# A change to a kernel

A Trainium2 kernel in raw Bass. Each change is traced through the code before it is run; then its result is given, and at the end why.

## The inputs

From the reference program:

~~~python
kernel_name = 'mk_decoder_postln_d2_seqx_r2_49fa31'
~~~

The reference program's inputs, by name, type and shape:

~~~text
x: float32 [2, 2048, 512]
ctx_1024: float32 [2, 77, 512]
L0_attn_A: float32 [512, 16, 16]
L0_attn_Bp: float32 [512, 16]
L0_attn_Cp: float32 [512, 16]
L0_attn_Dp: float32 [512]
L0_attn_Wg: float32 [512, 512]
L0_attn_bg: float32 [512]
L0_attn_gamma: float32 [512]
L0_attn_beta: float32 [512]
L0_xattn_Wk: float32 [512, 512]
L0_xattn_Wv: float32 [512, 512]
L0_xattn_bv: float32 [512]
L0_xattn_Wq: float32 [512, 512]
L0_xattn_bq: float32 [512]
L0_xattn_Wo: float32 [512, 512]
L0_xattn_bo: float32 [512]
L0_ffn_w_gate: float32 [1536, 512]
L0_ffn_w_up: float32 [1536, 512]
L0_ffn_w_down: float32 [512, 1536]
L1_attn_in_proj_w: float32 [2048, 512]
L1_attn_conv_w: float32 [1024, 1, 4]
L1_attn_conv_b: float32 [1024]
L1_attn_x_proj_w: float32 [33, 1024]
L1_attn_dt_proj_w: float32 [1024, 1]
L1_attn_dt_proj_b: float32 [1024]
L1_attn_A_log: float32 [16]
L1_attn_D: float32 [1024]
L1_attn_out_proj_w: float32 [512, 1024]
L1_attn_ln_g: float32 [1024]
L1_attn_ln_b: float32 [1024]
L1_xattn_Wq: float32 [512, 512]
L1_xattn_bq: float32 [512]
L1_xattn_Wk: float32 [512, 512]
L1_xattn_bk: float32 [512]
L1_xattn_Wv: float32 [512, 512]
L1_xattn_bv: float32 [512]
L1_xattn_Wo: float32 [512, 512]
L1_xattn_bo: float32 [512]
L1_ffn_rhs: float32 [512, 512]
~~~

## The kernel

This version passes the check below. Parts that the changes do not touch are left out, as marked.

~~~python
from contextlib import ExitStack
import numpy as np
import concourse.bass as bass
from concourse import mybir
ALU = mybir.AluOpType
ACT = mybir.ActivationFunctionType
AX = mybir.AxisListType
F32 = mybir.dt.float32
BF16 = mybir.dt.bfloat16
B, L, D = 2, 2048, 512
T = B * L
P = 128
# ... lines 13 to 16 left out
G = D // CH
# ... lines 18 to 20 left out
GB = 4
SQ = 10
LV = 7
class Scope:
    def __init__(self, nc, ctx, stage):
        self.nc, self.ctx, self.stage, self.sems = nc, ctx, stage, []
        ctx.callback(self.close)
    def start(self):
        for sem in self.sems:
            self.nc.gpsimd.sem_inc(sem)
        self.nc.all_engine_barrier()
    def close(self):
        if self.sems:
            self.nc.clear_and_free_semaphores(self.sems)
            self.nc.all_engine_barrier()
    def sb(self, name, shape, dt=F32):
        return self.ctx.enter_context(self.nc.sbuf_tensor(f"{self.stage}_{name}", shape, dt))
    def ps(self, name, shape, dt=F32):
        return self.ctx.enter_context(self.nc.psum_tensor(f"{self.stage}_{name}", shape, dt))
    def sem(self, name):
        self.sems.append(self.nc.alloc_semaphore(name=f"{self.stage}_{name}"))
        return self.sems[-1]
def gate_stage(nc, x_t, wg_t, bg, xgp):
    NT = 512
    with ExitStack() as ctx:
        s = Scope(nc, ctx, "gate")
        w = s.sb("w", [P, KD, D])
        bias = s.sb("bias", [P, KD])
        x = s.sb("x", [P, 2, KD, NT])
        g = s.sb("g", [P, 2, KD, NT])
        xg = s.sb("xg", [P, KD, TAU, CW])
        ps = s.ps("ps", [P, 2, KD, NT])
        w_in, x_in, x_free = s.sem("w_in"), [s.sem("x_in0"), s.sem("x_in1")], s.sem("x_free")
        mm, gated, prod, stored = s.sem("mm"), s.sem("gated"), s.sem("prod"), s.sem("stored")
        s.start()
        block = ctx.enter_context(nc.Block())
        x_v = x_t.rearrange("(k p) t -> p k t", p=P)
        @block.sync
        def _(sp):
            sp.dma_start(w[:], wg_t.rearrange("(k p) e -> p k e", p=P)).then_inc(w_in, 16)
            sp.dma_start(bias[:], bg).then_inc(w_in, 16)
            with sp.Fori(0, T // NT // 2) as i:
                for u in range(2):
                    sp.wait_ge(prod, 1 + i * (2 * KD))
                    sp.dma_start(x[:, u], x_v[:, :, bass.ds(i * 2 * NT + u * NT, NT)]).then_inc(x_in[u], 16)
            for k in range(KD):
                sp.wait_ge(prod, 1 + T // NT * KD)
                sp.dma_start(xgp.rearrange("(k p) t j -> k p t j", p=P)[k], xg[:, k]).then_inc(stored, 16)
            sp.wait_ge(stored, 1 + 16 * KD)
        @block.tensor
        def _(pe):
            pe.wait_ge(w_in, 33)
            with pe.Fori(0, T // NT // 2) as i:
                for u in range(2):
                    pe.wait_ge(x_in[u], 1 + i * 16 + 16)
                    pe.wait_ge(gated, 1 + i * (2 * KD))
                    for e in range(KD):
                        for k in range(KD):
                            last = nc.tensor.matmul(ps[:, u, e], w[:, k, e * P:(e + 1) * P], x[:, u, k],
                                                    start=(k == 0), stop=(k == KD - 1))
                        last.then_inc(mm, 1)
        @block.scalar
        def _(act):
            act.wait_ge(w_in, 33)
            with act.Fori(0, T // NT // 2) as i:
                for u in range(2):
                    act.wait_ge(prod, 1 + i * (2 * KD))
                    for e in range(KD):
                        act.wait_ge(mm, 1 + i * (2 * KD) + (u * KD + e + 1))
                        nc.scalar.activation(g[:, u, e], ps[:, u, e], ACT.Sigmoid,
                                             bias=bias[:, e:e + 1]).then_inc(gated, 1)
        @block.vector
        def _(dve):
            with dve.Fori(0, T // NT // 2) as i:
                for u in range(2):
                    dve.wait_ge(x_in[u], 1 + i * 16 + 16)
                    for e in range(KD):
                        dve.wait_ge(gated, 1 + i * (2 * KD) + (u * KD + e + 1))
                        o = xg[:, e, :, bass.ds(i * 64 + u * 32, NT // TAU)]
                        nc.vector.tensor_tensor(o, x[:, u, e].rearrange("p (j t) -> p t j", t=TAU),
                                                g[:, u, e].rearrange("p (j t) -> p t j", t=TAU),
                                                ALU.mult).then_inc(prod, 1)
def expand(eng, out, packed, mask):
    n = packed.shape[1]
    return eng.tensor_tensor(out.rearrange("p g (c m) -> p g c m", m=16),
                             packed.unsqueeze(2).broadcast_to([P, n, CH, 16]),
# ... lines 107 to 133 stand in the diff
        E1 = 2 * 4 + (SQ - 4)
        E2 = 2 * 5 + (SQ - 5)
        STORES = 3 + GB
        @block.sync
        def _(sp):
            sp.dma_start(msk[:], mask).then_inc(cst, 16)
# ... lines 140 to 156 stand in the diff
                    sp.dma_start(bc_d[bass.ds(hb, 1), :, :, 0:16].rearrange("a p g m -> (a p) g m"), r1[:, u, :, 0:16]).then_inc(out_d, 16)
                    sp.dma_start(bc_d[bass.ds(hb, 1), :, :, 16:32].rearrange("a p g m -> (a p) g m"), r2[:, u, :, 17:33]).then_inc(out_d, 16)
                    sp.wait_ge(h_ok[u], 1 + i * 2 + 2)
                    for g in range(GB):
                        sp.dma_start(hp_d[bass.ds(hb * (GB * CH) + g * CH, CH), TAU:2 * TAU], hd[:, u, g:g + 1],
                                     allow_slow_non_contiguous=True).then_inc(out_d, 16)
            n = 1 + HB * STORES
            sp.wait_ge(out_d, 1 + 16 * n)
            for t in range(TAU):
                sp.dma_start(tpk_d.rearrange("g (c t) k -> (g c) t k", t=TAU)[:, t], hp_d[:, TAU - t:2 * TAU - t]).then_inc(out_d, 16)
            sp.wait_ge(out_d, 1 + 16 * (n + TAU))
        def cur_p(u, m):
            return r2[:, u, :, 0:16] if m <= 3 else pws[:, u, m - 4]
        @block.gpsimd
# ... lines 171 to 191 stand in the diff
                            pe.wait_ge(ev1[u], 1 + i * E1 + (2 * m if m <= 4 else 8 + (m - 4)))
                            pe.wait_ge(ev2[u], 1 + i * E2 + (2 * m if m <= 5 else 10 + (m - 5)))
                        for g in range(GB):
                            n = 2 ** m if m < 4 else 0
                            nc.tensor.matmul(ps1[:, u, g, 0:16 + n], pbd[:, u, g], r1[:, u, g, 16 - n:32], start=True, stop=True)
                            rhs = r2[:, u, g, 0:16 + n] if m <= 3 else pws[:, u, m - 4, g]
                            last = nc.tensor.matmul(ps2[:, u, g, 0:16 + n], tbd[:, u, g], rhs, start=True, stop=True)
# ... lines 199 to 215 stand in the diff
                        if n:
                            nc.scalar.copy(r1[:, u, :, 16 - 2 * n:16 - n], ps1[:, u, :, 0:n]).then_inc(ev1[u], 1)
                        nc.scalar.copy(r1[:, u, :, 16:32], ps1[:, u, :, n:n + 16]).then_inc(ev1[u], 1)
# ... lines 219 to 228 stand in the diff
                            n = 2 ** k if k < 4 else 0
                            if n:
                                nc.vector.tensor_copy(r2[:, u, :, 16 + n:16 + 2 * n], ps2[:, u, :, 16:16 + n]).then_inc(ev2[u], 1)
                            if k == 4:
                                nc.vector.tensor_copy(r2[:, u, :, 32:33], ps2[:, u, :, 16:17]).then_inc(ev2[u], 1)
                            p_next = r2[:, u, :, 0:16] if k < 3 else pws[:, u, k - 3]
                            nc.vector.tensor_copy(p_next, ps2[:, u, :, 0:16]).then_inc(ev2[u], 1)
                        if m < SQ:
# ... lines 237 to 245 stand in the diff
    HB = G // GB
    with ExitStack() as ctx:
        s = Scope(nc, ctx, "ssm")
        msk, idn = s.sb("msk", [P, P]), s.sb("idn", [P, P])
        U = s.sb("U", [P, 2, GB, CW])
        pw = s.sb("pw", [P, 2, LV, GB, 16])
        bc = s.sb("bc", [P, 2, GB, 32])
        tpk = s.sb("tpk", [P, 2, GB, 16])
        bd = s.sb("bd", [P, 2, 2, GB, P])
        tb = s.sb("tb", [P, 2, GB, P])
        ob = s.sb("ob", [P, 2, GB, P])
        rg = s.sb("rg", [P, 2, GB, P])
        S = s.sb("S", [P, 2, GB, CW])
        Y = s.sb("Y", [P, 2, GB, CW])
        psa = s.ps("psa", [P, 2, GB, CW])
        psb = s.ps("psb", [P, 2, GB, CW])
        cst = s.sem("cst")
        loaded, stored, bdr, tob, trd, rgd, vmm, sev, kmm, kad, ymm, yev = [
            [s.sem(f"{n}{u}") for u in range(2)] for n in
            ("loaded", "stored", "bdr", "tob", "trd", "rgd", "vmm", "sev", "kmm", "kad", "ymm", "yev")]
        s.start()
        block = ctx.enter_context(nc.Block())
        xv = xgp.rearrange("(h g c) t j -> h (c t) g j", g=GB, c=CH)
        yv = ygp.rearrange("(h g c) t j -> h (c t) g j", g=GB, c=CH)
        xv = xgp.rearrange("(h g c) t j -> h g (c t) j", g=GB, c=CH)
        yv = ygp.rearrange("(h g c) t j -> h g (c t) j", g=GB, c=CH)
        LD = 3 + GB
        @block.sync
        def _(sp):
            sp.dma_start(msk[:], mask).then_inc(cst, 16)
            sp.dma_start(idn[:], ident).then_inc(cst, 16)
            with sp.Fori(0, HB // 2) as i:
                for u in range(2):
                    hb = i * 2 + u
                    sp.wait_ge(ymm[u], 1 + i)
                    sp.dma_start(bc[:, u], bc_d[bass.ds(hb, 1)].rearrange("a p g m -> (a p) g m")).then_inc(loaded[u], 16)
                    for g in range(GB):
                        sp.dma_start(U[:, u, g], xv[bass.ds(hb, 1), g].rearrange("a p j -> (a p) j")).then_inc(loaded[u], 16)
                    sp.dma_start(pw[:, u], pw_d[bass.ds(hb, 1)].rearrange("a p l g m -> (a p) l g m")).then_inc(loaded[u], 16)
                    sp.dma_start(tpk[:, u], tpk_d[bass.ds(hb * GB, GB)].rearrange("g p k -> p g k")).then_inc(loaded[u], 16)
        @block.scalar
        def _(act):
            with act.Fori(0, HB // 2) as i:
                for u in range(2):
                    act.wait_ge(trd[u], 1 + i + 1)
                    nc.scalar.copy(rg[:, u], psa[:, u, :, 0:P]).then_inc(rgd[u], 1)
                for u in range(2):
                    act.wait_ge(vmm[u], 1 + i + 1)
                    nc.scalar.copy(S[:, u], psa[:, u]).then_inc(sev[u], 1)
                for u in range(2):
                    act.wait_ge(ymm[u], 1 + i + 1)
                    act.wait_ge(stored[u], 1 + i * (16 * GB))
                    nc.scalar.copy(Y[:, u], psa[:, u]).then_inc(yev[u], 1)
                    act.wait_ge(yev[u], 1 + i + 1)
                    for g in range(GB):
                        act.dma_start(yv[bass.ds(i * 2 + u, 1), g].rearrange("a p j -> (a p) j"), Y[:, u, g]).then_inc(stored[u], 16)
            for u in range(2):
                act.wait_ge(stored[u], 1 + HB // 2 * 16 * GB)
        @block.gpsimd
        def _(pool):
            pool.wait_ge(cst, 33)
            with pool.Fori(0, HB // 2) as i:
                for u in range(2):
                    pool.wait_ge(loaded[u], 1 + i * (LD * 16) + LD * 16)
                    pool.wait_ge(kmm[u], 1 + i * LV)
                    expand(nc.gpsimd, bd[:, u, 1], bc[:, u, :, 0:16], msk[:]).then_inc(bdr[u], 1)
                    expand(nc.gpsimd, bd[:, u, 0], pw[:, u, 0], msk[:]).then_inc(bdr[u], 1)
                for l in range(1, LV):
                    for u in range(2):
                        if l == 1:
                            pool.wait_ge(trd[u], 1 + i + 1)
                        else:
                            pool.wait_ge(kmm[u], 1 + i * LV + l - 1)
                        expand(nc.gpsimd, bd[:, u, l % 2], pw[:, u, l], msk[:]).then_inc(bdr[u], 1)
        @block.vector
        def _(dve):
            dve.wait_ge(cst, 33)
            with dve.Fori(0, HB // 2) as i:
                for u in range(2):
                    dve.wait_ge(loaded[u], 1 + i * (LD * 16) + LD * 16)
                    dve.wait_ge(ymm[u], 1 + i)
                    expand(nc.vector, tb[:, u], tpk[:, u], msk[:]).then_inc(tob[u], 1)
                    expand(nc.vector, ob[:, u], bc[:, u, :, 16:32], msk[:]).then_inc(tob[u], 1)
                for l in range(LV):
                    for u in range(2):
# ... lines 331 to 333 left out
                        dve.wait_ge(kmm[u], 1 + i * LV + l + 1)
                        if l:
                            dve.wait_ge(kad[u], 1 + i * LV + l)
                        sv = S[:, u].rearrange("p g (b j) -> p g b j", b=B)[:, :, :, sh:]
                        kv = psb[:, u].rearrange("p g (b j) -> p g b j", b=B)[:, :, :, sh:]
                        nc.vector.tensor_tensor(sv, sv, kv, ALU.add).then_inc(kad[u], 1)
        @block.tensor
        def _(pe):
            pe.wait_ge(cst, 33)
            with pe.Fori(0, HB // 2) as i:
                for u in range(2):
                    pe.wait_ge(bdr[u], 1 + i * (LV + 1) + 1)
# ... lines 346 to 349 left out
                for u in range(2):
                    pe.wait_ge(rgd[u], 1 + i + 1)
                    pe.wait_ge(loaded[u], 1 + i * (LD * 16) + LD * 16)
# ... lines 353 to 355 left out
                for l in range(LV):
                    for u in range(2):
                        sh = 1 << l
                        pe.wait_ge(bdr[u], 1 + i * (LV + 1) + l + 2)
                        if l == 0:
                            pe.wait_ge(sev[u], 1 + i + 1)
                        pe.wait_ge(kad[u], 1 + i * LV + l)
# ... lines 363 to 367 left out
                for u in range(2):
                    pe.wait_ge(tob[u], 1 + i * 2 + 2)
                    pe.wait_ge(kad[u], 1 + i * LV + LV)
# ... lines 371 to 376 left out
def context_stage(nc, ctx_t, w, rows, keep, ident):
    with ExitStack() as ctx:
# ... lines 379 to 388 left out
        ps = s.ps("ps", [P, 8, 512])
        ld, ones, mm, ev = s.sem("ld"), s.sem("ones"), s.sem("mm"), s.sem("ev")
# ... lines 391 to 452 left out
class Norms:
    def __init__(self, s, name, parts=1):
# ... lines 455 to 459 left out
        self.stats, self.seen, self.aggr, self.root, self.rstd = [
            s.sem(f"{name}_{n}") for n in ("stats", "seen", "aggr", "root", "rstd")]
# ... lines 462 to 474 left out
def attn0_stage(nc, ygp, x_d, gamma, beta, bo, ident, keep, x2_d, amax_d):
    SC = float(D) ** -0.5
    with ExitStack() as ctx:
# ... lines 478 to 496 left out
        q = {n: s.sem(n) for n in names}
# ... lines 498 to 520 left out
        def _(pool):
# ... lines 522 to 524 left out
            with pool.Fori(0, NI) as i:
# ... lines 526 to 528 left out
                for u in range(NU):
                    pool.wait_ge(q["agm"], 1 + i * NU + u + 1)
                    nc.gpsimd.tensor_tensor(a[:, u], a[:, u], bt[:], ALU.add).then_inc(q["abt"], 1)
# ... lines 532 to 586 left out
        def _(dve):
            with dve.Fori(0, NI) as i:
# ... lines 589 to 596 left out
                for u in range(NU):
                    dve.wait_ge(q["abt"], 1 + i * NU + u + 1)
                    dve.wait_ge(q["xin"], 1 + i * (NU * 16) + NU * 16)
                    nc.vector.tensor_tensor(a[:, u], a[:, u], x[:, u], ALU.add).then_inc(q["sum"], 1)
# ... lines 601 to 616 left out
                for u in range(NU):
                    dve.wait_ge(q["vo"], 1 + i * NU + u + 1)
                    nc.vector.tensor_tensor(x1[:, u], big[:, u], x1[:, u], ALU.add).then_inc(q["res"], 1)
# ... lines 620 to 632 left out
TB = 512
def weights_stage(nc, w_up, w_gate, w_down, ident, upT, gateT, downT):
    with ExitStack() as ctx:
# ... lines 636 to 640 left out
        ps = s.ps("ps", [P, 4, 512])
        ld = [s.sem("ld0"), s.sem("ld1")]
        idl, mx, sk, iv, t1, t2, t3, tr, ev = [s.sem(n) for n in ("idl", "mx", "sk", "iv", "t1", "t2", "t3", "tr", "ev")]
# ... lines 644 to 657 left out
        def _(dve):
            for n in range(len(tiles)):
# ... lines 660 to 670 left out
                nc.vector.tensor_scalar(w[:, b], w[:, b], MAGIC, MAGIC, ALU.add, ALU.subtract).then_inc(t2, 1)
# ... lines 672 to 696 left out
class Scale:
    def __init__(self, s, name, n, keep):
# ... lines 699 to 701 left out
        self.ld, self.col, self.red, self.chain, self.ok = [s.sem(f"{name}_{n}") for n in ("ld", "col", "red", "chain", "ok")]
# ... lines 703 to 721 left out
def up_gate_stage(nc, scx, x2_d, amx_d, ident, upT, gateT, up_d, gate_d, amu_d, amg_d):
    with ExitStack() as ctx:
# ... lines 724 to 732 left out
        ps = s.ps("ps", [P, 6, TB])
        cst, xin, qa, qb, trd, tev, mm, ev, mxd, am_out = [s.sem(n) for n in ("cst", "xin", "qa", "qb", "trd", "tev", "mm", "ev", "mxd", "am_out")]
        st = [s.sem(f"st{n}") for n in range(NO)]
# ... lines 736 to 764 left out
        def _(dve):
            xs.dve_part(nc, dve)
            dve.wait_ge(xs.ok, 2)
            with dve.Fori(0, NB // 2) as i:
                dve.wait_ge(xin, 1 + i * 32 + 32)
                for v in range(2):
                    nc.vector.tensor_scalar(x[:, v], x[:, v], xs.mul, MAGIC, ALU.mult, ALU.add).then_inc(qa, 1)
# ... lines 772 to 821 left out
def gate_chain_stage(nc, scx, gate_d, amg_d, g2_d, am2_d):
    NB = 4
    with ExitStack() as ctx:
# ... lines 825 to 829 left out
        seen = s.sem("seen")
        gin, a1, a2, sg, b1, b2, pr, mxd, st = [s.sem(n) for n in ("gin", "a1", "a2", "sg", "b1", "b2", "pr", "mxd", "st")]
# ... lines 832 to 851 left out
        def _(pool):
            gs.pool_part(nc, pool)
            with pool.Fori(0, NI) as i:
                for u in range(NB):
                    pool.wait_ge(sg, 1 + i * NB + u + 1)
                    pool.sem_inc(seen)
                    nc.gpsimd.tensor_scalar(z[:, u], z[:, u], 65536.0, MAGIC, ALU.mult, ALU.add).then_inc(b1, 1)
# ... lines 859 to 866 left out
        def _(dve):
            gs.dve_part(nc, dve)
            dve.wait_ge(gs.ok, 2)
            with dve.Fori(0, NI) as i:
                for u in range(NB):
                    dve.wait_ge(gin, 1 + i * (NB * 16) + NB * 16)
                    nc.vector.tensor_scalar(g[:, u], g[:, u], gs.mul, MAGIC, ALU.mult, ALU.add).then_inc(a1, 1)
# ... lines 874 to 883 left out
def product_stage(nc, scx, g2_d, up_d, am2_d, amu_d, o_d, amo_d):
    NB = 4
    with ExitStack() as ctx:
# ... lines 887 to 893 left out
        seen = s.sem("seen")
        un, gin, zin, a1, a2, b1, b2, pr, mxd, st = [s.sem(n) for n in ("un", "gin", "zin", "a1", "a2", "b1", "b2", "pr", "mxd", "st")]
# ... lines 896 to 917 left out
        def _(pool):
# ... lines 919 to 921 left out
            with pool.Fori(0, NI) as i:
                for u in range(NB):
                    pool.wait_ge(zin, 1 + i * (NB * 16) + NB * 16)
                    pool.sem_inc(seen)
                    nc.gpsimd.tensor_scalar(z[:, u], z[:, u], us.mul, MAGIC, ALU.mult, ALU.add).then_inc(b1, 1)
        @block.vector
        def _(dve):
# ... lines 929 to 933 left out
            with dve.Fori(0, NI) as i:
                for u in range(NB):
                    dve.wait_ge(gin, 1 + i * (NB * 16) + NB * 16)
                    nc.vector.tensor_scalar(g[:, u], g[:, u], s2.mul, MAGIC, ALU.mult, ALU.add).then_inc(a1, 1)
# ... lines 938 to 944 left out
def down_stage(nc, scx, o_d, amo_d, downT, x2_d, x3_d):
    with ExitStack() as ctx:
# ... lines 947 to 954 left out
        ps = s.ps("ps", [P, NU, D])
        nn = Norms(s, "nn")
        un, st0, oin, xin, a1, a2, mm, res, yok, st = [s.sem(n) for n in ("un", "set", "oin", "xin", "a1", "a2", "mm", "res", "yok", "st")]
# ... lines 958 to 976 left out
        def _(dve):
# ... lines 978 to 981 left out
            with dve.Fori(0, NI) as i:
                dve.wait_ge(oin, 1 + i * 16 + 16)
                dve.wait_ge(mm, 1 + i * NU)
                nc.vector.tensor_scalar(q[:], o[:], os_.mul, MAGIC, ALU.mult, ALU.add).then_inc(a1, 1)
# ... lines 986 to 988 left out
                for u in range(NU):
                    dve.wait_ge(mm, 1 + i * NU + u + 1)
                    dve.wait_ge(yok, 1 + i * NU)
                    nc.vector.scalar_tensor_tensor(out=x[:, u], in0=ps[:, u], scalar=os_.s, in1=x[:, u], op0=ALU.mult, op1=ALU.add).then_inc(res, 1)
# ... lines 993 to 1016 left out
def dram(nc, name, shape, dt=F32):
    return nc.dram_tensor(name, shape, dt, kind="Internal").ap()
# ... lines 1019 to 1034 left out
NS = 16
NX = 2 * NS + 1
def inner_stage(nc, x3_d, ident, win_t, conv_w, conv_b, xp_t, xdt, dtw, dtb, a_log, sel_b, keepA, u_d, z_d, dt_d, w_d, xd_d, viol):
    with ExitStack() as ctx:
# ... lines 1039 to 1045 left out
        al = s.sb("al", [P, NS])
# ... lines 1047 to 1054 left out
        V, R, W = s.sb("V", [P, CB, TB]), s.sb("R", [P, CB, TB]), s.sb("W", [P, CB, TB])
# ... lines 1056 to 1062 left out
        ps = s.ps("ps", [P, 4, TB])
# ... lines 1064 to 1067 left out
        q = {n: s.sem(n) for n in names}
        zst = [s.sem(f"zst{n}") for n in range(NZ)]
# ... lines 1070 to 1246 left out
        def _(pool):
            def part(m, v):
# ... lines 1249 to 1251 left out
                for c in range(CB):
                    pool.wait_ge(q["dsum"], 1 + m * CB + c + 1)
                    nc.gpsimd.tensor_tensor(V[:, c], V[:, c], R[:, c], ALU.add).then_inc(q["dadd"], 1)
# ... lines 1255 to 1259 left out
        def _(dve):
# ... lines 1261 to 1275 left out
            def conv(n, c):
# ... lines 1277 to 1279 left out
                nc.vector.tensor_scalar(a, xi[:, c, 3:], cw[:, c, 3:4], cb[:, c:c + 1], ALU.mult, ALU.add).then_inc(q["cvc"], 1)
                for k in range(3):
                    dve.wait_ge(q["cvc"], 1 + n * (3 * CB) + 3 * c + k + 1)
                    o = nc.vector.scalar_tensor_tensor(out=a, in0=xi[:, c, k:k + TB], scalar=cw[:, c, k:k + 1], in1=a, op0=ALU.mult, op1=ALU.add)
# ... lines 1284 to 1288 left out
            def softplus_in(m):
                for c in range(CB):
# ... lines 1291 to 1294 left out
                    nc.vector.tensor_scalar(V[:, c], pd[:], wd[:, c:c + 1], bd[:, c:c + 1], ALU.mult, ALU.add).then_inc(q["vok"], 1)
# ... lines 1296 to 1298 left out
            def one_plus(m):
                for c in range(CB):
# ... lines 1301 to 1303 left out
                    nc.vector.tensor_scalar(W[:, c], R[:, c], 1.0, 1.0, ALU.add, ALU.subtract).then_inc(q["w1"], 1)
            def dts(m):
                for c in range(CB):
                    dve.wait_ge(q["ln"], 1 + m * CB + c + 1)
                    nc.vector.scalar_tensor_tensor(out=V[:, c], in0=V[:, c], scalar=0.0, in1=W[:, c], op0=ALU.max, op1=ALU.add).then_inc(q["dsum"], 1)
# ... lines 1309 to 1311 left out
            def bounds(m):
                for c in range(CB):
# ... lines 1314 to 1319 left out
                    nc.vector.tensor_tensor_scan(R[:, c], R[:, c], bnd[:, c % 2], hm[:, c:c + 1], ALU.mult, ALU.add).then_inc(q["bs"], 1)
# ... lines 1321 to 1347 left out
SH = NS // 2
EXP_LOW = 2.0611536224385579e-09
def scan_stage(nc, keepA, viol, ident, dt_d, w_d, xd_d, y_d):
# ... lines 1351 to 1353 left out
    with ExitStack() as ctx:
# ... lines 1355 to 1362 left out
        hc = s.sb("hc", [P, CB, NS])
        tmp = s.sb("tmp", [P, SH])
        fl, fa, fi = s.sb("fl", [P, 1]), s.sb("fa", [P, 1]), s.sb("fi", [P, 1], I32)
        ps = s.ps("ps", [P, CB, TC])
        names = ("cst", "f1", "f2", "f3", "ex", "db", "fx", "sn", "sv", "hcm", "mm", "yev", "z0", "seen", "sseen")
        q = {n: s.sem(n) for n in names}
        bin_ = [s.sem(f"bin{h}") for h in range(2)]
        din = [s.sem(f"din{n}") for n in range(ND)]
        yst = [s.sem(f"yst{n}") for n in range(2)]
# ... lines 1372 to 1376 left out
        def _(sp):
            sp.dma_start(idn[:], ident).then_inc(q["cst"], 16)
            with sp.Fori(0, NCH) as i:
                cols = bass.ds(i * TC, TC)
                for k in range(U):
                    h, c = divmod(k, CB)
                    if c == 0:
# ... lines 1384 to 1386 left out
                        sp.dma_start(Cm[:, h], xd_d[1 + NS + h * SH:1 + NS + (h + 1) * SH, cols].partition_broadcast(P)).then_inc(bin_[h], 16)
# ... lines 1388 to 1453 left out
        def _(dve):
# ... lines 1455 to 1462 left out
            with dve.Fori(0, B) as b:
# ... lines 1464 to 1466 left out
              with dve.Fori(0, NCH // B) as r:
                i = b * (NCH // B) + r
                for k in range(U):
# ... lines 1470 to 1475 left out
                    with dve.If(flag == 0):
                        nc.vector.tensor_tensor(tmp[:].unsqueeze(2), a[:, :, 0:1], carry, ALU.mult).then_inc(q["fx"], 1)
                        dve.drain()
                        nc.vector.tensor_tensor(x[:, :, 0:1], x[:, :, 0:1], tmp[:].unsqueeze(2), ALU.add)
                        nc.vector.memset(a[:, :, 0:1], 0.0)
                        dve.drain()
                        nc.vector.tensor_tensor_scan(x.rearrange("p s t -> p (s t)"), a.rearrange("p s t -> p (s t)"), x.rearrange("p s t -> p (s t)"), 0.0, ALU.mult, ALU.add)
                    with dve.If(flag == 1):
# ... lines 1484 to 1488 left out
                        nc.vector.tensor_tensor(x[:, :, 0:1], x[:, :, 0:1], tmp[:].unsqueeze(2), ALU.add)
                        dve.drain()
                        nc.vector.tensor_scalar(x[:, :, 0:1], x[:, :, 0:1], 100.0, -100.0, ALU.min, ALU.max)
                        with dve.Fori(1, TC) as t:
# ... lines 1493 to 1495 left out
                            nc.vector.tensor_tensor(x[:, :, bass.ds(t, 1)], x[:, :, bass.ds(t, 1)], tmp[:].unsqueeze(2), ALU.add)
# ... lines 1497 to 1502 left out
def outer_stage(nc, ln_g, ln_b, skip, wout_t, y_d, u_d, z_d, x3_d, x4_d):
    with ExitStack() as ctx:
        s = Scope(nc, ctx, "ou")
        mean = s.sb("mean", [P, P])
        gc, bc, dc = s.sb("gc", [P, CB]), s.sb("bc", [P, CB]), s.sb("dc", [P, CB])
        wo = s.sb("wo", [P, CB, D])
        eps = s.sb("eps", [P, 1])
        y, sq, z = s.sb("y", [P, 2, CB, TB]), s.sb("sq", [P, CB, TB]), s.sb("z", [P, CB, TB])
# ... lines 1511 to 1517 left out
        q = {n: s.sem(n) for n in names}
# ... lines 1519 to 1525 left out
        def _(sp):
            for t, v in ((gc, ln_g), (bc, ln_b), (dc, skip), (wo, wout_t.rearrange("(k p) e -> p k e", p=P))):
# ... lines 1528 to 1552 left out
        def _(pe):
# ... lines 1554 to 1561 left out
            with pe.Fori(0, NB // 2) as i:
                for v in range(2):
# ... lines 1564 to 1569 left out
                    for k in range(CB):
                        pe.wait_ge(q["sqd"], 1 + n * CB + k + 1)
                        last = nc.tensor.matmul(pm[:, 1], mean[:], sq[:, k], start=(k == 0), stop=(k == CB - 1))
# ... lines 1573 to 1575 left out
        def _(act):
            act.wait_ge(q["cst"], 1 + 16 * 6)
            with act.Fori(0, NB // 2) as i:
                for v in range(2):
# ... lines 1580 to 1582 left out
                    for c in range(CB):
                        nc.scalar.activation(sq[:, c], y[:, v, c], ACT.Square).then_inc(q["sqd"], 1)
# ... lines 1585 to 1587 left out
                    for c in range(CB):
                        nc.scalar.activation(y[:, v, c], y[:, v, c], ACT.Identity, bias=bc[:, c:c + 1], scale=gc[:, c:c + 1]).then_inc(q["gb"], 1)
# ... lines 1590 to 1594 left out
        def _(dve):
            with dve.Fori(0, NB // 2) as i:
                for v in range(2):
# ... lines 1598 to 1605 left out
                    for c in range(CB):
                        dve.wait_ge(q["uin"], 1 + n * 16 + 16)
                        dve.wait_ge(q["gb"], 1 + n * CB + c + 1)
                        nc.vector.scalar_tensor_tensor(out=y[:, v, c], in0=u[:, c], scalar=dc[:, c:c + 1], in1=y[:, v, c], op0=ALU.mult, op1=ALU.add).then_inc(q["du"], 1)
                    for a in range(NU):
                        dve.wait_ge(q["om"], 1 + n * NU + a + 1)
                        dve.wait_ge(q["xin"], 1 + n * 16 + 16)
                        nc.vector.tensor_tensor(x[:, a], po[:, a], x[:, a], ALU.add).then_inc(q["res"], 1)
# ... lines 1614 to 1621 left out
def final_stage(nc, x4_d, ident, wq, bq, wo_, bo, rhs_t, keep, out_d):
    SC = 1.0 / float(np.sqrt(np.float32(HD)))
    HPB = 4
    with ExitStack() as ctx:
# ... lines 1626 to 1648 left out
        q = {n: s.sem(n) for n in names}
# ... lines 1650 to 1653 left out
        orr = out_d.rearrange("(n a p) d -> n p a d", a=NU, p=P)
# ... lines 1655 to 1770 left out
        def _(dve):
# ... lines 1772 to 1778 left out
            for e in range(KD):
                nc.vector.tensor_scalar(rt[:, e], rt[:, e], ri[:, e:e + 1], MAGIC, ALU.mult, ALU.add).then_inc(q["w2"], 1)
# ... lines 1781 to 1786 left out
            with dve.Fori(0, NB) as i:
                for a in range(NU):
# ... lines 1789 to 1800 left out
                    nc.vector.tensor_reduce(sm[:, a % 2], pr[:, a % 2], AX.X, ALU.add).then_inc(q["smo"], 1)
# ... lines 1802 to 1808 left out
                for a in range(NU):
                    dve.wait_ge(q["om"], 1 + i * NU + a + 1)
                    nc.vector.tensor_tensor(x[:, a], big[:, a], x[:, a], ALU.add).then_inc(q["res"], 1)
# ... lines 1812 to 1825 left out
                for a in range(NU):
                    nc.vector.tensor_scalar(q5[:, a], at[:, a], li[:, a:a + 1], MAGIC, ALU.mult, ALU.add).then_inc(q["qa"], 1)
# ... lines 1828 to 1832 left out
                for a in range(NU):
                    dve.wait_ge(q["ia"], 1 + i * NU + a + 1)
                    nc.vector.tensor_tensor(q5[:, a], q5[:, a], at[:, a], ALU.add).then_inc(q["ib"], 1)
# ... lines 1836 to 1841 left out
def build(nc, x_d, x_t, ctx_t, w, ident, mask, e0, sel, out_d):
    with ExitStack() as ctx:
        sb = lambda n, sh: ctx.enter_context(nc.sbuf_tensor("keep_" + n, sh, F32))
        keep = {"m0": sb("m0", [P, KD, B * LC]), "c0": sb("c0", [1, B * LC]), "vo0": sb("vo0", [LC, B, D]),
                "k1": sb("k1", [P, KD, B * LC]), "v1": sb("v1", [LC, B, D])}
        keepA, viol = sb("A", [P, NS]), sb("viol", [P, 3])
        d = {n: dram(nc, "d_" + n, sh) for n, sh in (
            ("xg", [D, TAU, CW]), ("yg", [D, TAU, CW]), ("pw", [G // GB, P, LV, GB, 16]), ("bc", [G // GB, P, GB, 32]),
# ... lines 1850 to 1852 left out
        powers_stage(nc, w["a_pk"], w["at_pk"], w["b_pk"], w["c_pk"], w["d_pk"], e0, mask, d["pw"], d["bc"], d["hp"], d["tpk"])
        ssm_stage(nc, d["xg"], d["pw"], d["bc"], d["tpk"], mask, ident, d["yg"])
# ... lines 1855 to 1861 left out
        final_stage(nc, d["x4"], ident, w["wq1"], w["bq1"], w["wo1"], w["bo1"], w["rhs_t"], keep, out_d)
def kernel(**inp):
# ... lines 1864 to 1882 left out
    sel[1:1 + NS] = 1
# ... lines 1884 to 1902 left out
    out_d = nc.dram_tensor("out", (T, D), F32, kind="ExternalOutput").ap()
    build(nc, ap["x_d"], ap["x_t"], ap["ctx_t"], ap, ap["ident"], ap["mask"], ap["e0"], ap["sel"], out_d)
    r = run_bass_kernel_spmd(nc, [arrays], core_ids=[0])
    return r.results[0]["out"].reshape(B, L, D)
~~~

## The check

Each version is built for the chip and then run in the instruction-level simulator with its race detector on. The run must end, and the outputs must be finite and agree with the reference within bounds. A version can fail by a data race, a semaphore race, a deadlock, NaN or inf, wrong values, a read of memory that it has not written, or a refusal by the build. The simulator fills memory that was never written with NaN and refuses most reads of bytes that still belong to an earlier tile. The race detector takes semaphore waits and drains, with what follows from them, as order. Queue order serves between TensorE's matmuls and transposes, except in the row-tile case below; on another engine it does not order a compute instruction's write after an earlier compute instruction's read, whatever the distance. It also counts as data races, when nothing orders them, two engines on one PSUM bank and 32-partition quadrant, reads included; two matmuls from different row tiles of one tiling mode into one bank and quadrant; and two Pool instructions in which different Q7 cores both read or both write the same 16 partitions, the cores being counted from each operand's start partition. A wait on an engine's compute instruction covers its earlier compute instructions. Most reads of SBUF or PSUM bytes last written under another tensor's name are refused, padding included.

## Change 1, to the kernel above

~~~diff
--- before.py
+++ after.py
@@ -107,27 +107,27 @@
                              mask.rearrange("p (c m) -> p c m", m=16).unsqueeze(1).broadcast_to([P, n, CH, 16]), ALU.mult)
 def powers_stage(nc, a_pk, at_pk, b_col, c_col, dp_pk, e0, mask, pw_d, bc_d, hp_d, tpk_d):
     HB = G // GB
+    NS = 4
     with ExitStack() as ctx:
         s = Scope(nc, ctx, "pow")
         msk = s.sb("msk", [P, P])
         e0s = s.sb("e0s", [P, 1])
         zero = s.sb("zero", [P, KD, TAU])
-        r1 = s.sb("r1", [P, 2, GB, 32])
-        r2 = s.sb("r2", [P, 2, GB, 33])
-        bc = s.sb("bc", [P, 2, GB, 1])
-        dp = s.sb("dp", [P, 2, GB])
-        pbd = s.sb("pbd", [P, 2, GB, P])
-        tbd = s.sb("tbd", [P, 2, GB, P])
-        pws = s.sb("pws", [P, 2, LV, GB, 16])
-        h = s.sb("h", [P, 2, GB])
-        hd = s.sb("hd", [P, 2, GB])
-        ps1 = s.ps("ps1", [P, 2, GB, P])
-        ps2 = s.ps("ps2", [P, 2, GB, P])
-        psh = s.ps("psh", [P, 2, 512])
+        r1 = s.sb("r1", [P, NS, GB, 32])
+        r2 = s.sb("r2", [P, NS, GB, 33])
+        bc = s.sb("bc", [P, NS, GB, 1])
+        dp = s.sb("dp", [P, NS, GB])
+        pbd = s.sb("pbd", [P, NS, GB, P])
+        tbd = s.sb("tbd", [P, NS, GB, P])
+        pws = s.sb("pws", [P, NS, LV, GB, 16])
+        h = s.sb("h", [P, NS, GB])
+        hd = s.sb("hd", [P, NS, GB])
+        ps1 = s.ps("ps1", [P, NS, GB, P])
+        ps2 = s.ps("ps2", [P, NS, GB, P])
         cst, loaded, out_d = s.sem("cst"), s.sem("loaded"), s.sem("out_d")
         zset = s.sem("zset")
-        p_bd, t_bd, sq = [[s.sem(f"{n}{u}") for u in range(2)] for n in ("p_bd", "t_bd", "sq")]
-        ev1, ev2, c_bd, h_mm, h_ok = [[s.sem(f"{n}{u}") for u in range(2)] for n in ("ev1", "ev2", "c_bd", "h_mm", "h_ok")]
+        p_bd, t_bd, sq = [[s.sem(f"{n}{u}") for u in range(NS)] for n in ("p_bd", "t_bd", "sq")]
+        ev1, ev2, c_bd, h_mm, h_ok = [[s.sem(f"{n}{u}") for u in range(NS)] for n in ("ev1", "ev2", "c_bd", "h_mm", "h_ok")]
         s.start()
         block = ctx.enter_context(nc.Block())
         LOADS = 5
@@ -140,17 +140,17 @@
             sp.dma_start(e0s[:], e0).then_inc(cst, 16)
             sp.wait_ge(zset, 2)
             sp.dma_start(hp_d.rearrange("(k p) t -> p k t", p=P)[:, :, 0:TAU], zero[:]).then_inc(out_d, 16)
-            with sp.Fori(0, HB // 2) as i:
-                for u in range(2):
-                    hb = i * 2 + u
-                    sp.wait_ge(out_d, 1 + i * (2 * STORES * 16) + 16 )
+            with sp.Fori(0, HB // NS) as i:
+                for u in range(NS):
+                    hb = i * NS + u
+                    sp.wait_ge(out_d, 1 + i * (NS * STORES * 16) + 16 )
                     sp.dma_start(r1[:, u, :, 16:32], at_pk[:, bass.ds(hb * GB, GB), :]).then_inc(loaded, 16)
                     sp.dma_start(r2[:, u, :, 0:16], a_pk[:, bass.ds(hb * GB, GB), :]).then_inc(loaded, 16)
                     sp.dma_start(r1[:, u, :, 15:16], b_col[:, bass.ds(hb * GB, GB), :], allow_slow_non_contiguous=True).then_inc(loaded, 16)
                     sp.dma_start(r2[:, u, :, 16:17], c_col[:, bass.ds(hb * GB, GB), :], allow_slow_non_contiguous=True).then_inc(loaded, 16)
                     sp.dma_start(dp[:, u], dp_pk[:, bass.ds(hb * GB, GB)]).then_inc(loaded, 16)
-                for u in range(2):
-                    hb = i * 2 + u
+                for u in range(NS):
+                    hb = i * NS + u
                     sp.wait_ge(ev1[u], 1 + i * E1 + E1)
                     sp.wait_ge(ev2[u], 1 + i * E2 + E2)
                     sp.dma_start(pw_d[bass.ds(hb, 1)].rearrange("a p l g m -> (a p) l g m"), pws[:, u]).then_inc(out_d, 16)
@@ -171,21 +171,21 @@
         def _(pool):
             nc.gpsimd.memset(zero[:], 0.0).then_inc(zset, 1)
             pool.wait_ge(cst, 33)
-            with pool.Fori(0, HB // 2) as i:
-                pool.wait_ge(loaded, 1 + i * (2 * LOADS * 16) + 2 * LOADS * 16)
+            with pool.Fori(0, HB // NS) as i:
+                pool.wait_ge(loaded, 1 + i * (NS * LOADS * 16) + NS * LOADS * 16)
                 for m in range(SQ):
-                    for u in range(2):
+                    for u in range(NS):
                         if m:
                             pool.wait_ge(ev2[u], 1 + i * E2 + (2 * m if m <= 5 else 10 + (m - 5)))
                         expand(nc.gpsimd, pbd[:, u], cur_p(u, m), msk[:]).then_inc(p_bd[u], 1)
-                for u in range(2):
+                for u in range(NS):
                     pool.wait_ge(sq[u], 1 + i * SQ + SQ)
                     expand(nc.gpsimd, pbd[:, u], r2[:, u, :, 16:32], msk[:]).then_inc(c_bd[u], 1)
         @block.tensor
         def _(pe):
-            with pe.Fori(0, HB // 2) as i:
+            with pe.Fori(0, HB // NS) as i:
                 for m in range(SQ):
-                    for u in range(2):
+                    for u in range(NS):
                         pe.wait_ge(p_bd[u], 1 + i * SQ + m + 1)
                         pe.wait_ge(t_bd[u], 1 + i * SQ + m + 1)
                         if m:
@@ -199,17 +199,17 @@
                             if m == 4:
                                 last = nc.tensor.matmul(ps2[:, u, g, 16:17], tbd[:, u, g], r2[:, u, g, 16:17], start=True, stop=True)
                         last.then_inc(sq[u], 1)
-                for u in range(2):
+                for u in range(NS):
                     pe.wait_ge(c_bd[u], 1 + i + 1)
                     pe.wait_ge(h_ok[u], 1 + i * 2)
                     for g in range(GB):
-                        last = nc.tensor.matmul(psh[:, u, g:g + 1], pbd[:, u, g], r1[:, u, g, 15:16], start=True, stop=True)
+                        last = nc.tensor.matmul(ps1[:, u, g, 64:65], pbd[:, u, g], r1[:, u, g, 15:16], start=True, stop=True)
                     last.then_inc(h_mm[u], 1)
         @block.scalar
         def _(act):
-            with act.Fori(0, HB // 2) as i:
+            with act.Fori(0, HB // NS) as i:
                 for m in range(SQ):
-                    for u in range(2):
+                    for u in range(NS):
                         act.wait_ge(sq[u], 1 + i * SQ + m + 1)
                         act.wait_ge(t_bd[u], 1 + i * SQ + m + 1)
                         n = 2 ** m if m < 4 else 0
@@ -219,10 +219,10 @@
         @block.vector
         def _(dve):
             dve.wait_ge(cst, 33)
-            with dve.Fori(0, HB // 2) as i:
-                dve.wait_ge(loaded, 1 + i * (2 * LOADS * 16) + 2 * LOADS * 16)
+            with dve.Fori(0, HB // NS) as i:
+                dve.wait_ge(loaded, 1 + i * (NS * LOADS * 16) + NS * LOADS * 16)
                 for m in range(SQ + 1):
-                    for u in range(2):
+                    for u in range(NS):
                         if m:
                             k = m - 1
                             dve.wait_ge(sq[u], 1 + i * SQ + m)
@@ -237,9 +237,9 @@
                             if m:
                                 dve.wait_ge(ev1[u], 1 + i * E1 + (2 * m if m <= 4 else 8 + (m - 4)))
                             expand(nc.vector, tbd[:, u], r1[:, u, :, 16:32], msk[:]).then_inc(t_bd[u], 1)
-                for u in range(2):
+                for u in range(NS):
                     dve.wait_ge(h_mm[u], 1 + i + 1)
-                    nc.vector.tensor_tensor(h[:, u], psh[:, u, 0:GB], dp[:, u], ALU.add).then_inc(h_ok[u], 1)
+                    nc.vector.tensor_tensor(h[:, u], ps1[:, u, :, 64], dp[:, u], ALU.add).then_inc(h_ok[u], 1)
                     dve.wait_ge(h_ok[u], 1 + i * 2 + 1)
                     nc.vector.tensor_scalar(hd[:, u], h[:, u], e0s[:, 0:1], None, ALU.add).then_inc(h_ok[u], 1)
 def ssm_stage(nc, xgp, pw_d, bc_d, tpk_d, mask, ident, ygp):
~~~

### Trace

1. The diff, hunk by hunk.
   - Setup: a local `NS = 4` is added. r1, r2, bc, dp, pbd, tbd, pws, h, hd, ps1 and ps2 take `NS` slots instead of 2. `psh` is dropped, and the eight per-slot semaphore lists go to four entries.
   - Sync: `Fori(0, HB // NS)`, `hb = i * NS + u`, and the `out_d` threshold steps by `NS * STORES * 16`.
   - Pool: the `loaded` threshold and the slot loops.
   - Tensor: the slot loops, and the h matmul writes `ps1[:, u, g, 64:65]`.
   - Scalar: the slot loops.
   - Vector: the `loaded` threshold, the slot loops, and the h add reads `ps1[:, u, :, 64]`.

2. The name `NS`. The module has `NS = 16` later, for the scan stages. Does the local one leak? It is assigned inside `powers_stage`, so only that function and its nested blocks see 4. `sel[1:1 + NS]` elsewhere still uses 16. Closed.

3. Trip counts. In `expand` the mask splits 128 as (c m) with m=16, so CH=8, G=512/8=64 and HB=16. `HB // NS` is 4. The pairs (i,u) give hb 0..3, 4..7, and finally 12..15, so all 16 blocks are covered with no remainder.

4. `out_d` and `loaded`. STORES = 3+4 = 7: the pws store, two bc stores and four hp stores. The initial zero store adds 16, and s.start adds 1. At i=0 the wait is 17. At i=1 it is 1+4·7·16+16 = 465, which is all 28 stores of trip 0 plus the zero store. At i=3 it is 1+3·448+16 = 1361. The end is n = 1+16·7 = 113, a wait of 1809. Each wait is for the complete sum issued so far, so no partial completion can satisfy it early. `loaded`: 4·5·16 = 320 per trip, so the thresholds are 321, 641, up to 1281, again full sums. Closed.

5. Space. ps1 per slot is GB·P·4 = 4·128·4 = 2048 bytes, exactly one bank, so four banks. ps2 takes another four. The total is 16384 bytes of 16384 per partition, and `psh` no longer asks for two. It fits, with slot u of ps1 alone in its bank. SBUF growth is about 14 KiB per partition: pbd and tbd 4096 each, pws 3584, r1 and r2 about 1 KiB each, the rest tiny. The stage then holds well under 40 KiB of its own. Semaphores grow by 16, with 36 in this stage.

6. Legality of the new operands. The h matmul has a [128,1] fp32 output inside one bank at column g·128+64. The squares use columns 0..16+n with n at most 8, so up to 24, and column 16 is copied at m=4. Column 64 is therefore free of data overlap. All matmuls have `start=True`. Does clearing the bits of the whole bank hurt a neighbouring group? None is left accumulating, and the clear touches bits, not data. The vector add has one PSUM input, `ps1[:, u, :, 64]` with shape [128,4], and dp in SBUF. It is legal, and the four columns are written by the four h matmuls before `h_mm`. Closed.

7. PSUM ordering for the moved matmul. Formerly h went to its own bank in `psh`; now it shares bank u of ps1 with the squares, which ScalarE evacuates. Is the last evacuation finished before the h matmul writes? The evacuation for m=9 is `nc.scalar.copy(r1[:, u, :, 16:32], ps1[:, u, :, n:n + 16]).then_inc(ev1[u], 1)` with n=0, gated by `act.wait_ge(sq[u], 1 + i * SQ + m + 1)`, which is 11 at i=0.
   - ev1 per trip: m=0..3 give two increments each (8) and m=4..9 one each (6), so 14 = E1. The m=9 copy brings ev1[u] from 14 to 15, counting the start increment.
   - The h matmul waits `c_bd[u] >= 2` and `h_ok[u] >= 1` at i=0. The second is met by the start increment alone.
   - c_bd comes from Pool after `pool.wait_ge(sq[u], 1 + i * SQ + SQ)`, also 11. That wait orders Pool after the PE's m=9 matmuls, not after the ScalarE copy.
   - PE's latest ev1 wait is at m=9: `8 + (m - 4)` = 13, threshold 14, the m=8 copy. VectorE's latest, for tbd, is the same value.
   - Only sync waits for E1 (threshold 15), and it releases nothing to PE within this trip.

8. Can another chain close it? Pool's earlier waits are on ev2 and sq, and VectorE's t_bd for m=9 rests on the m=8 copy. At i=1, `h_ok[u] >= 3` covers trip 0's h work only. So in every trip, for every u, both the ScalarE read of ps1 bank u and the PE write to it follow sq=SQ with no edge between them. The bytes differ (columns 0..15 against 64), but the Trainium skill's PSUM page states that TensorE writing and ScalarE reading one bank and quadrant collide even at different addresses. The check counts that as a data race.

9. The VectorE read of column 64. `dve.wait_ge(h_mm[u], 1 + i + 1)` orders it after PE. Against ScalarE's m=9 copy, VectorE again holds nothing above ev1 threshold 14. The two reads share bank u and are also unordered, a second pair of the same kind.

10. Reuse in the next trip. PE's m=0 matmul writes ps1[u] after t_bd, which VectorE raises after its h add in its own order, so that read is covered. The loads behind t_bd also follow sync's full ev1 wait, which covers the m=9 copy. This boundary holds; the gap is only inside a trip.

11. Weighing. Counts, space and shapes hold, and no wait forms a cycle. The fault is the missing edge from the last ScalarE evacuation of ps1[u] to the h matmul and h add in the same bank. It is absent on every trip, and a detector that takes semaphores as order should meet it in the first one. The forecast is a data race in PSUM.

Verdict before the run: it fails with a data race (chance of passing: 4 in 100).

### Result

The version failed with a data race.

~~~text
PsumBankConflict: PSUM bank conflict (core 0): PE WRITE(pow_ps1) and the earlier Activation READ(pow_ps1) both use PSUM bank 0, partitions 0-31, and nothing orders them: the earlier instruction is Activation instruction #85 and engine PE is only synchronized with Activation instructions through #84.
Prior Instruction I-1577 : ACT TensorCopy wait:S[pow_t_bd0]>=R[Activation_tmp_1573] out=[dt.float32@pow_r1_set+16:[[512, 128], [32, 4], [1, 16]]] in=[dt.float32@pow_ps1_set:[[2048, 128], [128, 4], [1, 16]]]  update:S[pow_ev10]++1
Current Instruction I-1398 :  PE Matmult wait:S[pow_h_ok0]>=R[PE_tmp_1395] out=[dt.float32@pow_ps1_set+64:[[2048, 128], [1, 1]]] in=[dt.float32@pow_r1_set+15:[[512, 128], [1, 1]], dt.float32@pow_pbd_set:[[2048, 128], [1, 128]]] start_tensor_calc=True stop_tensor_calc=True tile_size=(128, 128) tile_position=(0, 0) 
~~~

## Trying a fix

Steps 7 to 9 found this fault. The later PE write to `pow_ps1_set+64` in bank 0 is the h matmul. Activation instruction #85, incrementing `pow_ev10`, is the m=9 copy; PE is synchronized only through #84. The repair makes PE await the full E1 count.

~~~diff
--- before.py
+++ after.py
@@ -202,4 +202,5 @@
                 for u in range(NS):
                     pe.wait_ge(c_bd[u], 1 + i + 1)
+                    pe.wait_ge(ev1[u], 1 + i * E1 + E1)
                     pe.wait_ge(h_ok[u], 1 + i * 2)
                     for g in range(GB):
~~~

E1 is 14, so the wait is for 15 on trip 0, reached by the m=9 copy of that slot. The h add follows through `h_mm`, which closes the pair of step 9. The copy waits only on `sq` and `t_bd`, both independent of the h work, so no cycle forms. The next trip's `ev1` increments follow PE through `h_mm` and `t_bd`. Space is unchanged; the remaining risk is a second fault hidden so far. Chance of passing: 93 in 100.

The patched version passed the check.

The run confirms that the full `ev1` wait closes the conflict; the patched version was not run on a chip. The patch cures the fault and keeps the four slots and h in `ps1`. It gives up the overlap of a slot's h matmuls with its m=9 copy. The same wait on Pool, before it raises `c_bd[u]`, would order the pair too, but no run tested that.

## Why change 1 failed

The deciding rule is bank by quadrant, not bytes. It comes from the message and from the Trainium skill's PSUM page, which says hardware does not arbitrate such a collision and colliding reads return wrong data. The hazard is therefore real on a chip; whether the two overlap there is not run. Before the change h went to `psh`, whose banks ScalarE never read in `powers_stage`.

The trace in hindsight. Step 7 decided it, and step 8 rules out other chains and names the bank rule. The result confirms the ScalarE and PE pair in slot 0.

Step 6 is loose in two places. The slice `0:16 + n` with n=8 ends at column 23, not 24. The phrase "column 16 is copied at m=4" names no tensor and holds for `ps2` only; ps1's columns at m=4 are 0..15. The finding depends on neither.

Step 9's second pair, the VectorE h add against the m=9 copy, was not reported. In the patched version it is closed too, since `h_mm` now follows PE's wait on the full E1.

To carry over. When a result is moved from its own PSUM bank into unused columns of a shared bank, check that its write and its later read are each ordered, by a wait or a chain of waits, against every other engine's accesses to the same bank and quadrants, since disjoint columns do not prevent the conflict.
